# A change to a kernel

A Trainium2 kernel in raw Bass. Each change is traced through the code before it is run; then its result is given, and at the end why.

## The inputs

From the reference program:

~~~python
kernel_name = 'mk_conv_seq_d2_conv_nhwc128_r2_6e53fd'
~~~

The reference program's inputs, by name, type and shape:

~~~text
x: float32 [1, 256, 256, 64]
L0_conv_mask: float32 [1, 256, 256]
L0_conv_ln_w: float32 [64]
L0_conv_ln_b: float32 [64]
L0_conv_W_ap: float32 [64, 64]
L0_conv_b_ap: float32 [64]
L0_conv_W_ag: float32 [64, 64]
L0_conv_b_ag: float32 [64]
L0_conv_W_bp: float32 [64, 64]
L0_conv_b_bp: float32 [64]
L0_conv_W_bg: float32 [64, 64]
L0_conv_b_bg: float32 [64]
L0_conv_W_z: float32 [64, 64]
L0_conv_b_z: float32 [64]
L1_conv_ln1_w: float32 [64]
L1_conv_ln1_b: float32 [64]
L1_conv_left1: float32 [64, 64]
L1_conv_left2: float32 [64, 64]
L1_conv_right1: float32 [64, 64]
L1_conv_right2: float32 [64, 64]
L1_conv_ln2_w: float32 [64]
L1_conv_ln2_b: float32 [64]
L1_conv_out_w: float32 [64, 64]
L1_conv_gate: float32 [64, 64]
~~~

## The kernel

This version passes the check below. Parts that the changes do not touch are left out, as marked.

~~~python
from contextlib import ExitStack
import concourse.bass as bass
from concourse import mybir
F32 = mybir.dt.float32
BF16 = mybir.dt.bfloat16
ALU = mybir.AluOpType
ACT = mybir.ActivationFunctionType
P = 128
C = 64
N = 256
HALVES = N // P
EPS = 1e-5
ROOT_C = C ** 0.5
NEWTON = -0.375 ** 0.5
GUESS = 520673632.0
I32 = mybir.dt.int32
COLS = 8
STEPS = P // COLS
GRP = 16
GROUPS = P // GRP
CHUNKS = HALVES * GROUPS
CG = 8
GROUPS_C = C // CG
RING = 4
WORDS = 4
CHUNK_RING = 4
STAGED = 4
ONES = 1
START = 4
def after(n):
    return START + 1 + n
QUADRANTS = [("z", 0, 0), ("z", 1, 0), ("z", 0, 1), ("z", 1, 1),
             ("x", 0, 0), ("x", 1, 0), ("x", 1, 1), ("x", 0, 1),
             ("p", 1, 1), ("p", 1, 0), ("p", 0, 0), ("p", 0, 1)]
X_BASE, P_BASE, LAST_BASE, M_END = 4 * STEPS, 8 * STEPS, 11 * STEPS, 12 * STEPS
def step(m):
    kind, rh, ch = QUADRANTS[m // STEPS]
    return kind, rh, ch, COLS * (m % STEPS)
def chunk_of(k):
    gens = [(0, "rhs", "col", 0), (0, "lhs", "row", 0), (0, "lhs", "row", 1), (0, "rhs", "col", 1)]
    if k < 4 * CHUNKS:
        layer, op, kind, half = gens[k // CHUNKS]
        i = k % CHUNKS
    elif k < 6 * CHUNKS:
        layer, op, kind, half = 1, ("lhs", "rhs")[k % 2], "row", 1
        i = (k - 4 * CHUNKS) // 2
    else:
        layer, op, kind, half = 1, ("rhs", "lhs")[k // CHUNKS - 6], "row", 0
        i = k % CHUNKS
    return layer, op, kind, half, i % GROUPS, i // GROUPS
DIRECT = 2 * CHUNKS
K_END = 8 * CHUNKS
LOAD_OF = {}
# ... lines 54 to 60 left out
FIRST_OF = {}
LAST_OF = {}
# ... lines 63 to 65 left out
NEEDS = [2 * CHUNKS, 3 * CHUNKS, 4 * CHUNKS, 4 * CHUNKS, 6 * CHUNKS, 7 * CHUNKS, 8 * CHUNKS, 8 * CHUNKS]
RESTORED = {3: "lhs", 7: "rhs"}
UNITS = 2 * GROUPS_C
Z_LAGS = dict(load=-2, stats=0, centre=1, norm=3, low=4, turn_x=4, xt=5,
              col=5, store=6, project=5, gates=6, make=7)
X_LAGS = dict(turn=0, turn_out=0, mix=1, load=1, add=2, keep=3, stats=3, root=3, centre=4,
              norm=4, low=5, turn_x=6, xt=6, store=7, project=0, gates=0, make=1)
P_LAGS = dict(stats=0, root=0, centre=0, norm=1, turn=1, turn_out=2, mix=2, spread=-1,
              gate=1, gate_out=3, scale=3, load=3, residual=4, store=5, gate_load=-3, project=0, gates=1, make=1)
LATE_Z_LAGS = dict(Z_LAGS, norm=3, low=4, turn_x=5, xt=6, col=6, store=7)
LAGS = {
    "z": Z_LAGS,
    "last z": LATE_Z_LAGS,
    "z in contraction": LATE_Z_LAGS,
    "first of second half": dict(LATE_Z_LAGS, project=1, gates=1, make=2, load=-4),
    "second half": dict(LATE_Z_LAGS, project=1, gates=1, make=1, load=-4),
    "x with chunks": X_LAGS,
    "x in contraction": X_LAGS,
    "x every other tick": dict(X_LAGS, stats=4, root=4, centre=5, norm=5, low=6,
                               turn_x=7, xt=7, store=8),
    "p with chunks": P_LAGS,
    "p in contraction": dict(P_LAGS, gate_out=2, spread=0, gate_load=-3),
    "p alone": dict(P_LAGS, centre=1, norm=2, turn=2, turn_out=3, mix=3, spread=0, gate=2, gate_out=3, scale=4,
                    load=3, residual=4, store=5),
}
def schedule():
    ticks = []
    def tick(phase, m=None, halves=(), unit=None, spill=None):
        ticks.append((phase, m, tuple(halves), unit, spill))
    def contraction(q, steps={}, spills={}):
        for u in range(UNITS):
            tick("z in contraction", steps.get(u), unit=(q, u), spill=spills.get(u))
    for m in range(3 * STEPS):
        tick("z", m, [m])
    for m in range(3 * STEPS, Z_HALF):
        tick("last z", m)
    late = dict(zip((1, 3, 4, 6), range(Z_HALF, Z_LATE)))
    for i in range(8):
        tick("second half" if i else "first of second half", late.get(i), [48 + 2 * i, 49 + 2 * i], spill={4:(0,0,0),6:(0,0,1)}.get(i))
    contraction(0, dict(zip((0, 1, 2, 3, 5, 6, 8, 9), range(Z_LATE, 4 * STEPS))),
                {0:(0,0,2),2:(0,0,3),5: (0, 1, 0), 8: (0, 1, 1), 12: (0, 1, 2), 15: (0, 1, 3)})
    for n in range(STEPS):
        tick("x with chunks", X_BASE + n, [64 + 2 * n, 65 + 2 * n])
    contraction(1)
    for n in range(STEPS):
        tick("x with chunks", X_BASE + STEPS + n, [96 + 2 * n, 97 + 2 * n])
    contraction(2)
    for n in range(STEPS):
        tick("x in contraction", X_BASE + 2 * STEPS + n, unit=(3, n))
    for n in range(2 * STEPS):
        tick("x every other tick", X_BASE + 3 * STEPS + n // 2 if n % 2 == 0 else None,
             [128 + 2 * n, 129 + 2 * n], spill=(1, 0, (n - 20) // 3) if n in (20, 23, 26, 29) else None)
# ... lines 118 to 132 left out
Z_HALF, Z_LATE = 52, 56
OTHERS_AT = 5
ACT_LOADS = 3
OTHERS_GAP = 3
OTHERS_DONE = OTHERS_AT + 4 * OTHERS_GAP
TICKS = schedule()
T_END = len(TICKS)
STRETCHED = ('x with chunks',)
# ... lines 141 to 153 left out
                steps.setdefault((stage, at), []).append(m)
                of_half[(stage, "step", m)] = at
    return steps, halves, of_half
DUE_STEPS, DUE_HALVES, TICK_OF = due_stages()
for _q in range(3):
    _ahead = next(t for t, tick in enumerate(TICKS) if tick[3] == (_q, UNITS - 4))
    for _m in range(X_BASE + _q * STEPS, X_BASE + _q * STEPS + RING):
        DUE_STEPS[("load", TICK_OF[("load", "step", _m)])].remove(_m)
        DUE_STEPS.setdefault(("load", _ahead + (_q == 0)), []).append(_m)
def due(stage, t, kinds="zxp"):
    return [m for m in DUE_STEPS.get((stage, t), []) if step(m)[0] in kinds]
def due_halves(stage, t):
    return DUE_HALVES.get((stage, t), [])
def unit_at(t):
    return TICKS[t][3] if 0 <= t < T_END else None
POOL_MASKS = 3 * C // 4
MASK_FIRST = 22
def mask_by_vector(n):
    return n % 2 == 1
def mask_tick(n):
    return MASK_FIRST + min(n, 32) + max(0, n - 32) // 2
def masks_at(t, by_vector):
    return [n for n in range(POOL_MASKS) if mask_tick(n) == t and mask_by_vector(n) == by_vector]
def masks_through(n, by_vector):
    return sum(mask_by_vector(i) == by_vector for i in range(n + 1))
VECTOR_MASKS = {0: ("lhs", 1, 2), 1: ("lhs", 0, 2), 2: ("rhs", 0, 2)}
def together(h):
    return 4 * CHUNKS <= h // 2 < 6 * CHUNKS
def ring_before(n):
    return n - CHUNK_RING
def ring_uses(n):
    return (n - DIRECT) // CHUNK_RING + 1
def by_rows(m):
    return step(m)[0] == "x" or step(m)[1] == 1
def rows_through(m):
    return sum(by_rows(n) for n in range(m + 1))
def source_of(n):
    layer, _, kind, half, _, other = chunk_of(FIRST_OF[n])
    rh, ch = (half, other) if kind == "row" else (other, half)
    return QUADRANTS.index(("z" if layer == 0 else "x", rh, ch))
def load_tick(n):
    stored = TICK_OF[("store", "step", STEPS * (source_of(n) + 1) - 1)]
    if n < DIRECT + CHUNK_RING:
        return max(stored, TICK_OF[("store", "step", Z_LATE - 1)]) + 4+n-DIRECT
    free = TICK_OF[("project", 2 * LAST_OF[ring_before(n)] + 1)]
    return max(stored, free)
LOADS_AT = {}
for _n in sorted(FIRST_OF):
    LOADS_AT.setdefault(load_tick(_n), []).append(_n)
def count_groups():
    groups, before = 0, {}
    for _, _, halves, unit, _ in TICKS:
        for h in halves:
            before[h] = groups
        if unit and unit[1] % 2:
            groups += 1
    return before
GROUPS_BEFORE = count_groups()
def first_after_contraction(h):
    return GROUPS_BEFORE[h] != GROUPS_BEFORE.get(h - 2, 0)
def centre_on_pool(m):
    return m < P_BASE or m >= LAST_BASE
def by_newton(m):
    return m < X_BASE or m >= LAST_BASE
def newton_pair(m):
    return m // 2 if m < X_BASE else (m - LAST_BASE + X_BASE) // 2
def steps_of_pair(pair):
    m = 2 * pair
    return (m, m + 1) if m < X_BASE else (m - X_BASE + LAST_BASE, m - X_BASE + LAST_BASE + 1)
def low_on_pool(m):
    return m < X_BASE and (m<48 or m%2==1) or X_BASE <= m < P_BASE and (m % 2 == 1 or m >= X_BASE + 3 * STEPS)
LOWERED = [sum(low_on_pool(n) == low_on_pool(m) for n in range(m + 1)) for m in range(P_BASE)]
CENTRED = []
for _m in range(M_END):
    CENTRED.append(sum(centre_on_pool(n) == centre_on_pool(_m) for n in range(_m + 1)))
def triangle_layers(nc, x, mask, ln_w, ln_b, W_ap, b_ap, W_ag, b_ag, W_bp, b_bp, W_bg, b_bg,
# ... lines 230 to 232 left out
    xt_dram = [nc.dram_tensor(f"xt{n}", [HALVES, P, GROUPS, N, GRP], BF16).ap() for n in range(2)]
    xcol_dram = nc.dram_tensor("xcol", [HALVES, P, P, P], BF16).ap()
    x1_dram = nc.dram_tensor("x1", [N, N, C], F32).ap()
    spill_dram = [nc.dram_tensor(f"spill{n}", [P, HALVES, C, P], F32).ap() for n in range(2)]
    with ExitStack() as ctx:
        def sb(name, shape, dt=F32):
            return ctx.enter_context(nc.sbuf_tensor(name, shape, dt))
        def sem(name):
            return ctx.enter_context(nc.semaphore(name))
        operand = {"lhs": sb("lhs", [P, HALVES, C, P]), "rhs": sb("rhs", [P, HALVES, C, P])}
        quad = sb("quad", [P, P, C])
        lhs_0 = operand["lhs"][:, 0].rearrange("p c j -> p (c j)")
        quad_0 = quad[:, :, :].rearrange("p j c -> p (j c)")
        def quadrant(q):
            if q == 3:
                return lhs_0.rearrange("p (c b n) -> p c b n", c=C, b=2)
            if q == 7:
                return quad_0.rearrange("p (g j c) -> p j g c", g=GROUPS_C, c=CG)
            return (quad_0 if q < 4 else lhs_0).rearrange("p (j c) -> p j c", c=C)
        def operand_of(layer, op, kh):
            if layer == 1 and op == "lhs" and kh == 0:
                return quad_0.rearrange("p (c j) -> p c j", j=P)
            return operand[op][:, kh]
# ... lines 256 to 259 left out
        mask_kj, mask_ki = masks[:, 0], masks[:, 1]
# ... lines 261 to 287 left out
        banks = [ctx.enter_context(nc.psum_tensor(f"bank{n}", [P, 2, 512], F32)) for n in range(2)]
        ps_t = ctx.enter_context(nc.psum_tensor("ps_t", [P, COLS // 2, P], F32))
        mask_table = ps_t[:, :, :].rearrange("p (kh op) j -> p kh op j", op=2)
        ps_w = ctx.enter_context(nc.psum_tensor("ps_w", [P, COLS, C], F32))
# ... lines 292 to 294 left out
        ps_x = ctx.enter_context(nc.psum_tensor("ps_x", [P, 2, COLS, P], BF16))
# ... lines 296 to 298 left out
        def mixed_in(m):
            return ps_w2 if m < P_BASE and m % 2 else ps_w[:, :, :]
        def place_of_x(m):
            return m % 2 if m < X_BASE else 0
# ... lines 303 to 324 left out
        projected, gated, made = sem("projected"), sem("gated"), sem("made")
        masked_p, masked_v, masked_e = sem("masked_p"), sem("masked_v"), sem("masked_e")
# ... lines 327 to 331 left out
        def low_by(m):
            if m < 0:
                return low_v, START
            return low_p if low_on_pool(m) else low_v, START + LOWERED[m]
        def centred_by(m):
            if m < 0:
                return centred_v, START
            return centred_p if centre_on_pool(m) else centred_v, START + CENTRED[m]
        def newton_of(pair):
            return newton_p if 2 * pair < X_BASE else newton_b
        def centred_in(m):
            return words[:, m % WORDS] if m < P_BASE else xc[:, m % 2]
        def root_of(m):
            if by_newton(m):
                return newton_of(newton_pair(m))[:, 2 + m // 2 % 2, m % 2]
            return rstd[:, m % 2]
        scratch = quad[:, :, :].rearrange("p j c -> p (j c)")
        at = [0]
        def temp(rows, width):
            at[0] += width
            assert at[0] <= P * C
            return scratch[0:rows, at[0] - width:at[0]]
# ... lines 354 to 357 left out
        OWN_STAGED = X_BASE - STAGED
        def sig_both(s):
            return sig[:, s].rearrange("p c t -> p (c t)").rearrange("p (o c t) -> p o c t", o=2, c=C)
        def col_buffer(m):
            if m < OWN_STAGED:
                slot = (m // 2) % 2 + (2 if m >= Z_LATE else 0)
                return chunk[:, slot, P * COLS * (m % 2):P * COLS * (m % 2 + 1)]
            return cols_staged[m - OWN_STAGED]
# ... lines 366 to 382 left out
        PAIRED = X_BASE + 2 * STEPS + 1
        opair_2 = masks[:, 0].rearrange("p h n -> p (h n)").rearrange("p (n k) -> p n k", k=P)
        def opair_of(m):
            return opair_2 if PAIRED <= m < P_BASE and m % 2 else opair[:, :, :]
        def pairs_of_buffers(m):
            return 2 if PAIRED <= m < P_BASE else 1
        def gchunk_of(w):
            return gchunk if w < CHUNKS else chunk[:, w % 2]
        def column(v):
            return v.rearrange("(c a) -> c a", a=1)
        def row(v):
            return v.rearrange("(a c) -> a c", a=1)
        def set_loads(n):
            dst, wg, wv, bg, bv, layer = sets[n]
            todo = [(raw[n][:, 0:C], wg)]
            if wv is not None:
                todo.append((raw[n][:, C:2 * C], wv))
            if bg is not None:
                todo += [(bias_row[n][:, 0:C], row(bg)), (bias_row[n][:, C:2 * C], row(bv))]
            return todo
        def norm_loads(n):
            w, b = ((ln_w, ln_b), (ln1_w, ln1_b))[n]
            return [(norm_w[n], column(w)), (norm_b[n], column(b))]
        FIRST_SET, OTHER_SETS = 1, (0, 2, 3, 4)
# ... lines 407 to 417 left out
        FIRST_LOADED = 16 * len(first_loads)
        LOADED = 16 * (len(loads) + len(act_loads) + len(sp_loads) + len(loads_diag))
        def by_group(columns):
            return columns.rearrange("p (g j r) -> p j g r", g=GROUPS, r=GRP)
        def by_vector(columns):
            return columns.rearrange("p (j g r) -> p j g r", g=GROUPS, r=GRP)
        block = ctx.enter_context(nc.Block())
        @block.sync
        def _(sp):
            for s in x_stored:
                sp.sem_inc(s, 16)
            def load_x(m):
                kind, rh, ch, c0 = step(m)
                sp.wait_ge(*centred_by(m - RING))
                if m - RING >= X_BASE:
                    sp.wait_ge(x_stored[m % RING], 16 * ((m - RING - X_BASE) // RING + 2))
                if m == P_BASE:
                    for n in range(RING):
                        sp.wait_ge(x_stored[n], 16 * (4 * STEPS // RING + 1))
                src = x1_dram if kind == "p" else x3
                sp.dma_start(xin[:, m % RING], src[rh * P:(rh + 1) * P, ch * P + c0:ch * P + c0 + COLS, :]
                             ).then_inc(x_landed[m % RING], 16)
            def load_chunk(n):
                layer, _, kind, half, group, other = chunk_of(FIRST_OF[n])
                dst, landed = chunk[:, n % CHUNK_RING], chunk_landed[n % CHUNK_RING]
                if n < DIRECT + CHUNK_RING:
                    sp.wait_ge(projected, after(2 * CHUNKS - 1))
                    for b in range(4):
                        sp.wait_ge(col_stored[b], 16 * ((Z_LATE if n < DIRECT + 2 else OWN_STAGED) - 2 * STEPS) // 4)
                elif n >= DIRECT + CHUNK_RING:
                    sp.wait_ge(projected, after(2 * LAST_OF[ring_before(n)] + 1))
# ... lines 449 to 461 left out
            def load_gate(m):
                _, rh, ch, c0 = step(m)
                w = (m - P_BASE) // 2
                if w == 0:
                    for b in range(2):
                        sp.wait_ge(xt_stored[b], 16 * (rows_through(P_BASE - 1) // 4))
                if w == CHUNKS:
                    sp.wait_ge(projected, after(2 * K_END - 1))
                sp.wait_ge(gate_spread, after(w - 1 if w < CHUNKS else w - 2))
                sp.dma_start(gchunk_of(w).rearrange("p (g j r) -> p g j r", g=GROUPS, r=GRP),
                             xt_dram[1][rh, :, :, ch * P + c0:ch * P + c0 + GRP, :]
                             ).then_inc(gchunk_landed[w % 2], 16)
            def store_x(m):
                _, rh, ch, c0 = step(m)
                sp.wait_ge(added, after(m - X_BASE))
                sp.dma_start(x1_dram[rh * P:(rh + 1) * P, ch * P + c0:ch * P + c0 + COLS, :],
                             xin[:, m % RING]).then_inc(x_stored[m % RING], 16)
            def store_xt(m):
                kind, rh, ch, c0 = step(m)
                pair = m // 2
                sp.wait_ge(xt_done, after(m))
                sp.dma_start(xt_dram[kind == "x"][rh, :, :, ch * P + c0 - COLS:ch * P + c0 + COLS, :],
                             xt[:, pair % 2]).then_inc(xt_stored[pair % 2], 16)
            def store_cols(m):
                _, rh, _, c0 = step(m)
                sp.wait_ge(col_done, after(m))
                sp.dma_start(xcol_dram[rh, :, c0:c0 + COLS, :],
                             col_buffer(m).rearrange("p (j r) -> p j r", r=P)
                             ).then_inc(col_stored[m % 4], 16)
            def store_out(m):
                _, rh, ch, c0 = step(m)
                sp.wait_ge(summed, after(m - P_BASE))
                sp.dma_start(out3[rh * P:(rh + 1) * P, ch * P + c0:ch * P + c0 + COLS, :],
                             xin[:, m % RING]).then_inc(x_stored[m % RING], 16)
            def spill(layer, kh, part):
                if layer == 0:
                    if kh == 0:
                        last = 2 * C // 4 + C // 16 * (part + 1) - 1
                        sp.wait_ge(masked_p, masks_through(last, False))
                        sp.wait_ge(masked_e, masks_through(last, True))
                    else:
                        sp.wait_ge(masked_v, UNITS // 4 * (part + 1))
                else:
                    sp.wait_ge(made, after(2 * (NEEDS[4] - (0 if kh else CHUNKS)) - 1))
                cs = slice(C // 4 * part, C // 4 * (part + 1))
                sp.dma_start(spill_dram[layer][:, kh, cs, :],
                             operand["lhs" if layer == 0 else "rhs"][:, kh, cs, :]
                             ).then_inc(spilled[layer][kh], 16)
            def restore(layer, group):
                q = 2 if layer == 0 else 6
                if group == 0:
                    for kh in range(HALVES):
                        sp.wait_ge(spilled[layer][kh], 16 * 4)
                sp.wait_ge(contracted, after(GROUPS_C * q + group))
                cs = slice(CG * group, CG * (group + 1))
                sp.dma_start(operand["lhs" if layer == 0 else "rhs"][:, :, cs, :],
                             spill_dram[layer][:, :, cs, :]).then_inc(restored[group], 16)
            for m in range(RING):
# ... lines 520 to 553 left out
        def _(pool):
            g = nc.gpsimd
            for s in (centred_p, low_p, summed, var_done, rooted):
                pool.sem_inc(s, START)
            g.memset(ident[:, :], 0.0).then_inc(idents, 1)
            for w in (*w_out, w_pairs):
# ... lines 560 to 563 left out
            g.memset(ones_b[:, :], 1.0)
            pool.wait_ge(idents, 2)
            g.affine_select(out=ident[:, :], in_=ident[:, :], compare_op=ALU.not_equal, fill=1.0,
                            base=0, pattern=[[-1, P]], channel_multiplier=1).then_inc(idents, 1)
            chain = [0]
            def link(ins):
                chain[0] += 1
                ins.then_inc(prep_p, 1)
                pool.wait_ge(prep_p, chain[0])
            g.memset(fold, 0.0)
            g.memset(bias_at, 0.0)
# ... lines 575 to 577 left out
            link(g.memset(bias_at[:, ONES:ONES + 1], 1.0))
            pool.wait_ge(idents, 3)
            for h in range(2):
                last = g.tensor_scalar(fold_rows[:, 1:, h], ident[0:C, 1:C], ROOT_C, None, ALU.mult)
            link(last)
            link(g.memset(fold[0:1, 2:], -ROOT_C))
            def prepare_bias(n):
                if n == 0:
                    pool.wait_ge(loaded, LOADED)
                if n % 2 == 0:
                    link(g.tensor_copy(bz_part[n // 2], bz if n == 0 else bz_rest[n // 2 - 1]))
                else:
                    link(g.tensor_tensor(bz_rest[n // 2], bz if n == 1 else bz_rest[0], bz_part[n // 2],
                                         ALU.subtract))
                if n == 4:
                    for i in range(3):
                        last = g.tensor_copy(bz_rows[32 * i:32 * i + 1, :], bz_part[i][32 * i:32 * i + 1, :])
                    link(last)
            def mask_operand(n):
                kh, c = n // (C // 4) % 2, 4 * (n % (C // 4))
                op, table = ("rhs", mask_kj) if n < 2 * C // 4 else ("lhs", mask_ki)
                if n == 0:
                    pool.wait_ge(masks_turned, 1)
                if c == 0:
                    pool.wait_ge(made, after(CHUNKS * (n // (C // 4) + 1) - 1))
                part = operand[op][:, kh, c:c + 4, :]
                g.tensor_tensor(part, part, table[:, kh, 0:P].unsqueeze(1).broadcast_to([P, 4, P]),
                                ALU.mult).then_inc(masked_p, 1)
            def root(m):
                if m - 2 >= X_BASE:
                    pool.wait_ge(normed, after(m - 2))
                pool.wait_ge(stats_done, after(m))
                g.tensor_tensor(var[:, m % 2], stats[:, m % 4, :, 2], c_eps[:, :], ALU.add).then_inc(var_done, 1)
                pool.wait_ge(var_done, after(m - X_BASE))
                g.tensor_tensor(rstd[:, m % 2], var[:, m % 2], minus_half[:, :], ALU.pow
                                ).then_inc(rooted, 1)
            def centre(m):
                kind, _, _, c0 = step(m)
                h = m % 2
                pool.wait_ge(stats_done, after(m))
                if m - 2 >= P_BASE:
                    pool.wait_ge(turned, after(m - X_BASE - 2))
                elif m >= WORDS:
                    pool.wait_ge(x_turned, after(min(m - WORDS, P_BASE - 1) if m < P_BASE else P_BASE - 1))
                else:
                    pool.wait_ge(ones_put, 1)
                if m >= LAST_BASE:
                    g.tensor_tensor(xc[:, h].rearrange("p t (g c) -> p t g c", c=CG), quadrant(7)[:, c0:c0 + COLS],
                                    stats[:, m % 4, :, 1:2].unsqueeze(3).broadcast_to([P, COLS, GROUPS_C, CG]),
                                    ALU.subtract).then_inc(centred_p, 1)
                    return
                src, lo = (quadrant(4)[:, c0:c0 + COLS], 0) if kind == "p" else (xin[:, m % RING], 1)
                g.tensor_tensor(centred_in(m)[:, :, lo:], src[:, :, lo:],
                                stats[:, m % 4, :, 1:2].broadcast_to([P, COLS, C - lo]),
                                ALU.subtract).then_inc(centred_p, 1)
            def low(m):
                n = m % WORDS
                pool.wait_ge(normed, after(m))
                g.tensor_tensor(parts[:, n, :, 1:, 0], words[:, n, :, 1:], parts[:, n, :, 1:, 1],
                                ALU.subtract).then_inc(low_p, 1)
            def add_residual(m):
                pool.wait_ge(scaled, after(m - P_BASE))
                pool.wait_ge(x_landed[m % RING], 16 * (m // RING + 1))
                g.tensor_tensor(xin[:, m % RING], xin[:, m % RING], gt[:, m % 2], ALU.add
                                ).then_inc(summed, 1)
            for t in range(T_END):
                for m in due("low", t):
                    if low_on_pool(m):
                        low(m)
                for n in masks_at(t, False):
                    mask_operand(n)
                for m in due("centre", t):
# ... lines 650 to 659 left out
        def _(act):
# ... lines 661 to 670 left out
            def prepare_first():
                act.wait_ge(prep_p, 2)
                act.wait_ge(first_loaded, FIRST_LOADED)
                a.activation(put_bias[0][:, ONES:ONES + 1], norm_b[0], ACT.Copy)
                a.activation(scaled_w[FIRST_SET], raw[FIRST_SET], ACT.Copy, scale=norm_w[0]).then_inc(prep_a, 1)
            def keep_first():
                act.wait_ge(prep_pe, 1)
                a.activation(sets[FIRST_SET][0][:, 0, :], prep_ps[FIRST_SET], ACT.Copy).then_inc(prep_a, 1)
            def prepare_other(i):
                n = OTHER_SETS[i]
                if i == 0:
                    act.wait_ge(loaded, LOADED)
                    a.activation(put_bias[1][:, ONES:ONES + 1], norm_b[1], ACT.Copy)
                    a.activation(ln2[:, 0:1], ln2[:, 0:1], ACT.Copy, scale=ROOT_C)
                a.activation(scaled_w[n], raw[n], ACT.Copy, scale=norm_w[sets[n][5]]).then_inc(scaled_a, 1)
            def keep_other(i):
                n = OTHER_SETS[i]
                act.wait_ge(prep_pe, 2 + i)
                w = C if sets[n][2] is None else 2 * C
                a.activation(sets[n][0][:, 0, :], prep_ps[n][:, 0:w], ACT.Copy).then_inc(kept_a, 1)
            def keep_masks():
                act.wait_ge(prep_pe, 2 + len(OTHER_SETS))
                a.activation(mask_ki[:, 0, :], ps_t[:, 0:2, :].rearrange("p a b -> p (a b)"), ACT.Copy)
                a.activation(mask_ki[:, 1, :], ps_t[:, 2:4, :].rearrange("p a b -> p (a b)"), ACT.Copy
                             ).then_inc(masks_turned, 1)
                act.wait_ge(masks_turned, 1)
                a.activation(mask_table[:, :, 1, :], mask_kj[:, :, 0:P], ACT.Copy).then_inc(masks_turned, 1)
            def gates(h):
                s = h % 2
                act.wait_ge(projected, after(h))
                act.wait_ge(made, after(h - 2))
                if together(h):
                    v = banks[s][:, :, :].rearrange("p b (t o c) -> p o c (b t)", o=2, c=2 * C)
                    a.activation(sig_both(s), v[:, :, 0:C, :], ACT.Sigmoid).then_inc(gated, 1)
                    return
                v = banks[s][:, :, :].rearrange("p b (t c) -> p c (b t)", c=2 * C)
                a.activation(sig[:, s], v[:, 0:C, :], ACT.Sigmoid).then_inc(gated, 1)
            def put_bias_of(m):
                act.wait_ge(added, after(m - X_BASE - 2))
                a.activation(mixed_in(m), bz.unsqueeze(1).broadcast_to([P, COLS, C]), ACT.Copy).then_inc(biased, 1)
            def turn_out(m):
                o = m - X_BASE
# ... lines 713 to 738 left out
            def col_out(m):
                act.wait_ge(x_turned, after(m))
                if 2 * STEPS <= m - 4 < Z_LATE - 4:
                    act.wait_ge(col_stored[m % 4], 16 * ((m - 4 - 2 * STEPS) // 4 + 1))
                elif m < 2 * STEPS + 4:
                    act.wait_ge(projected, after(m - 4))
                a.activation(col_buffer(m).rearrange("p (j r) -> p j r", r=P), ps_x[:, m % 2], ACT.Copy
                             ).then_inc(col_done, 1)
            def gate_out(m):
                n, h = m - P_BASE, m % 2
                act.wait_ge(gate_mm, after(n))
                act.wait_ge(summed, after(n - 2))
                if n < 2:
                    act.wait_ge(x_turned, after(P_BASE - 1))
                a.activation(gt[:, h], ps_g[h], ACT.Sigmoid).then_inc(gate_sig, 1)
            def spread_gate(m):
                w = (m - P_BASE) // 2
                act.wait_ge(gchunk_landed[w % 2], 16 * (w // 2 + 1))
                act.wait_ge(gate_mm, after(2 * w - 3))
                if w == 1:
                    act.wait_ge(mixed, after(4 * STEPS - 1))
                a.activation(by_vector(gspread[w % 2]), by_group(gchunk_of(w)), ACT.Copy).then_inc(gate_spread, 1)
# ... lines 761 to 814 left out
        def _(dve):
            v = nc.vector
            for s in (stats_done, rooted_z, centred_v, normed, low_v, made, added, scaled):
                dve.sem_inc(s, START)
            v.memset(words[:, :, :, 0:1], 1.0).then_inc(ones_put, 1)
            dve.wait_ge(idents, 3)
            v.tensor_copy(ident_b[:, :], ident[:, :]).then_inc(basics, 1)
            def keep_first():
                w = sets[FIRST_SET][0]
                dve.wait_ge(prep_a, 2)
                v.tensor_tensor(w[:, 1, :], prep_ps[FIRST_SET], w[:, 0, :], ALU.subtract).then_inc(ready, 1)
            def keep_other(i):
                n = OTHER_SETS[i]
                w = C if sets[n][2] is None else 2 * C
                dve.wait_ge(kept_a, i + 1)
                if i == len(OTHER_SETS) - 1:
                    dve.wait_ge(prep_p, 10)
                v.tensor_tensor(sets[n][0][:, 1, :], prep_ps[n][:, 0:w], sets[n][0][:, 0, :],
                                ALU.subtract).then_inc(ready, 1)
            def make(h):
# ... lines 835 to 846 left out
                dve.wait_ge(gated, after(h))
                if h // 2 == 4 * CHUNKS:
                    dve.wait_ge(turned, after(3 * STEPS - 1))
                if together(h):
                    v0 = GRP * group + h % 4 * (COLS // 2)
                    for o, name in enumerate(("lhs", "rhs")):
                        ps = banks[s][:, :, :].rearrange("p b (t o c) -> p o c (b t)", o=2, c=2 * C)
                        last = v.tensor_tensor(operand_of(1, name, other)[:, :, v0:v0 + COLS // 2],
                                               ps[:, o, C:2 * C, :], sig_both(s)[:, o], ALU.mult)
                    last.then_inc(made, 1)
                    return
                dst = operand_of(layer, op, other)[:, :, GRP * group + COLS * s:GRP * group + COLS * (s + 1)]
                ps = banks[s][:, :, :].rearrange("p b (t c) -> p c (b t)", c=2 * C)
                v.tensor_tensor(dst, ps[:, C:2 * C, :], sig[:, s], ALU.mult).then_inc(made, 1)
            def mask_operand(n):
                kh, c = n // (C // 4) % 2, 4 * (n % (C // 4))
                op, of = ("rhs", 1) if n < 2 * C // 4 else ("lhs", 0)
                if n == min(i for i in range(POOL_MASKS) if mask_by_vector(i)):
                    dve.wait_ge(masks_turned, 2)
                dve.wait_ge(made, after(CHUNKS * (n // (C // 4) + 1) - 1))
                part = operand[op][:, kh, c:c + 4, :]
                v.tensor_tensor(part, part, mask_table[:, kh, of].unsqueeze(1).broadcast_to([P, 4, P]),
                                ALU.mult).then_inc(masked_e, 1)
            def mask_unit(q, u):
                op, low_kh, high_kh = VECTOR_MASKS[q]
                table, half = (mask_ki, P * (q == 1)) if op == "lhs" else (mask_kj, P)
                dve.wait_ge(made, after(2 * NEEDS[q] - 1))
                dve.wait_ge(masks_turned, 1)
                part = operand[op][:, low_kh:high_kh, CG // 2 * u:CG // 2 * (u + 1), :]
                if q == 0:
                    v.tensor_tensor(part[:, 0], part[:, 0], mask_table[:, low_kh, 0].unsqueeze(1).broadcast_to(
                        [P, CG // 2, P]), ALU.mult).then_inc(masked_v, 1)
                    return
                v.tensor_tensor(part, part, table[:, low_kh:high_kh, half:half + P].unsqueeze(2).broadcast_to(
                    [P, high_kh - low_kh, CG // 2, P]), ALU.mult).then_inc(masked_v, 1)
            def statistics(m):
                kind, _, _, c0 = step(m)
                h = m % 2
                dve.wait_ge(*centred_by(m - 4))
                if m - 4 < X_BASE or m - 4 >= LAST_BASE:
                    dve.wait_ge(rooted_z, after(newton_pair(m - 4)))
                elif m - 4 < LAST_BASE:
                    dve.wait_ge(var_done, after(m - 4 - X_BASE))
                if kind == "z":
                    dve.wait_ge(x_landed[m % RING], 16 * (m // RING + 1))
                if kind == "x":
# ... lines 893 to 905 left out
                last.then_inc(stats_done, 1)
            unfinished, other_since = [], [True]
            def root(pair, n):
                count = 9 * pair
                minus_var, term = (newton_of(pair)[:, i] for i in range(2))
                result = newton_of(pair)[:, 2 + pair % 2]
                if n == 0:
                    dve.wait_ge(rooted_z, after(pair - 1))
                    dve.wait_ge(stats_done, after(steps_of_pair(pair)[1]))
                    if 2 * pair == X_BASE:
                        dve.wait_ge(quad_done, after(8 * GROUPS_C - 1))
                    v.tensor_scalar(minus_var, stats[:, 2 * (pair % 2):2 * (pair % 2) + 2, :, 2],
                                    C * EPS, NEWTON, ALU.add, ALU.mult).then_inc(newton, 1)
                if n == 1:
                    dve.wait_ge(newton, count + 1)
                    v.tensor_scalar(guess[:, :, :].bitcast(I32), minus_var.bitcast(I32), -0.5, GUESS, ALU.mult, ALU.add
                                    ).then_inc(newton, 1)
                if n in (2, 7):
                    dve.wait_ge(newton, count + n)
                    v.tensor_tensor(term, minus_var, guess[:, :, :], ALU.mult).then_inc(newton, 1)
                if n == 3:
                    dve.wait_ge(newton, count + 3)
                    v.tensor_tensor(square[:, :, :], term, guess[:, :, :], ALU.mult).then_inc(newton, 1)
                if n == 4:
                    dve.wait_ge(newton, count + 4)
                    v.tensor_tensor(term, term, guess[:, :, :], ALU.mult).then_inc(newton, 1)
                if n == 5:
                    dve.wait_ge(newton, count + 5)
                    v.scalar_tensor_tensor(term, term, -1.25 / NEWTON, square[:, :, :], ALU.add, ALU.mult
                                           ).then_inc(newton, 1)
                if n == 6:
                    dve.wait_ge(newton, count + 6)
                    v.scalar_tensor_tensor(guess[:, :, :], term, 1.875, guess[:, :, :], ALU.add, ALU.mult
                                           ).then_inc(newton, 1)
                if n == 8:
                    dve.wait_ge(newton, count + 8)
                    v.scalar_tensor_tensor(term, term, -0.5 / NEWTON, guess[:, :, :], ALU.mult, ALU.mult
                                           ).then_inc(newton, 1)
                if n == 9:
                    dve.wait_ge(newton, count + 9)
                    dve.wait_ge(normed, after(steps_of_pair(pair)[0] - 3))
                    v.scalar_tensor_tensor(result, term, 1.5, guess[:, :, :], ALU.add, ALU.mult
                                           ).then_inc(rooted_z, 1)
            def root_next():
                pair, n = unfinished.pop()
                root(pair, n)
                other_since[0] = False
                if n < 9:
                    unfinished.append((pair, n + 1))
            def root_in_gap():
                if unfinished and other_since[0]:
                    root_next()
                other_since[0] = True
            def add(m):
                dve.wait_ge(mixed, after(m - X_BASE))
                dve.wait_ge(x_landed[m % RING], 16 * (m // RING + 1))
                v.tensor_tensor(xin[:, m % RING], xin[:, m % RING], mixed_in(m), ALU.add
                                ).then_inc(added, 1)
            def centre(m):
                kind, _, _, c0 = step(m)
                h = m % 2
                if m - 2 >= P_BASE:
                    dve.wait_ge(turned, after(m - X_BASE - 2))
                else:
                    dve.wait_ge(x_turned, after(P_BASE - 1))
                dve.wait_ge(stats_done, after(m))
                src, lo = (quadrant(4)[:, c0:c0 + COLS], 0) if kind == "p" else (xin[:, m % RING], 1)
                v.tensor_tensor(centred_in(m)[:, :, lo:], src[:, :, lo:],
                                stats[:, m % 4, :, 1:2].broadcast_to([P, COLS, C - lo]),
                                ALU.subtract).then_inc(centred_v, 1)
            def normalise(m):
                h, lo = m % 2, 0 if m >= P_BASE else 1
                dve.wait_ge(*centred_by(m))
                dve.wait_ge(*((rooted_z, after(newton_pair(m))) if by_newton(m) else (rooted, after(m - X_BASE))))
                v.tensor_tensor(centred_in(m)[:, :, lo:], centred_in(m)[:, :, lo:],
                                root_of(m).unsqueeze(2).broadcast_to([P, COLS, C - lo]),
                                ALU.mult).then_inc(normed, 1)
            def low(m):
                n = m % WORDS
                dve.wait_ge(normed, after(m))
                v.tensor_tensor(parts[:, n, :, 1:, 0], words[:, n, :, 1:], parts[:, n, :, 1:, 1],
                                ALU.subtract).then_inc(low_v, 1)
            def scale(m):
                n, h = m - P_BASE, m % 2
                dve.wait_ge(gate_sig, after(n))
                dve.wait_ge(mixed, after(m - X_BASE))
                v.tensor_tensor(gt[:, h], ps_w[:, :, :], gt[:, h], ALU.mult).then_inc(scaled, 1)
            for t in range(T_END):
                halves = due_halves("make", t)
# ... lines 995 to 1053 left out
        def _(pe):
# ... lines 1055 to 1058 left out
            def prepare(n):
                w = C if sets[n][2] is None else 2 * C
                dst = prep_ps[n][:, 0:w]
                mm(dst, fold, scaled_w[n], start=True, stop=False)
                last = mm(dst, put_bias[sets[n][5]], raw[n], start=False, stop=sets[n][3] is None)
                if sets[n][3] is not None:
                    last = mm(dst, bias_at, bias_row[n], start=False, stop=True)
                return last
            def prepare_first():
                pe.wait_ge(prep_p, 4)
                pe.wait_ge(prep_a, 1)
                pe.wait_ge(first_loaded, FIRST_LOADED)
                prepare(FIRST_SET).then_inc(prep_pe, 1)
            def prepare_other(i):
                pe.wait_ge(scaled_a, i + 1)
                if i == 0:
                    pe.wait_ge(loaded, LOADED)
                else:
                    pe.wait_ge(ready, 1 + i)
                prepare(OTHER_SETS[i]).then_inc(prep_pe, 1)
            def turn_masks():
                pe.wait_ge(ready, 1 + len(OTHER_SETS))
                for kh in range(HALVES):
                    for ih in range(HALVES):
                        last = nc.tensor.transpose(ps_t[:, 2 * kh + ih, :],
                                                   mask_kj[:, ih, kh * P:(kh + 1) * P], ident[:, :])
                last.then_inc(prep_pe, 1)
            def project(h):
# ... lines 1087 to 1098 left out
                else:
                    n = LOAD_OF[k]
                    pe.wait_ge(chunk_landed[n % CHUNK_RING], 16 * ring_uses(n))
                    buf = chunk[:, n % CHUNK_RING]
                pe.wait_ge(made, after(h - 2))
                if first_after_contraction(h):
                    pe.wait_ge(quad_done, after(GROUPS_BEFORE[h] - 2 + s))
                if together(h):
                    ps = banks[s][:, :, :].rearrange("p b (t c) -> p (b t) c", c=4 * C)
                    for n in range(COLS // 2):
                        vec = h % 4 * (COLS // 2) + n
                        x_vec = buf.rearrange("p (j r) -> p j r", r=GRP)[:, :, vec]
                        mm(ps[:, n, :], x_vec, w_both[:, 0].rearrange("p o c -> p (o c)"), start=True, stop=False)
                        last = mm(ps[:, n, :], x_vec, w_both[:, 1].rearrange("p o c -> p (o c)"),
                                  start=False, stop=True)
                    last.then_inc(projected, 1)
                    return
                w = (w_lhs if op == "lhs" else w_rhs)[layer]
                ps = banks[s][:, :, :].rearrange("p b (t c) -> p (b t) c", c=2 * C)
                for n in range(COLS):
                    vec = COLS * s + n
                    if CHUNKS <= k < DIRECT:
                        x_vec = buf[:, group, :, vec]
                    elif kind == "row":
                        x_vec = buf.rearrange("p (j r) -> p j r", r=GRP)[:, :, vec]
                    else:
                        x_vec = buf.rearrange("p (j r) -> p j r", r=P)[:, vec, :]
                    mm(ps[:, n, :], x_vec, w[:, 0, :], start=True, stop=False)
                    last = mm(ps[:, n, :], x_vec, w[:, 1, :], start=False, stop=True)
                last.then_inc(projected, 1)
            def contract(q, u):
                e, part = GROUPS_C * q + u // 2, u % 2
                if u == 0:
                    pe.wait_ge(made, after(2 * NEEDS[q] - 1))
                if q == 0:
                    pe.wait_ge(masked_p, masks_through(2 * C // 4 + u, False))
                    pe.wait_ge(masked_e, masks_through(2 * C // 4 + u, True))
                if q in VECTOR_MASKS:
                    pe.wait_ge(masked_v, UNITS * q + u + 1)
                if part == 0:
                    if q in RESTORED:
                        pe.wait_ge(restored[u // 2], 16 * (1 + q // 4))
                    pe.wait_ge(quad_done, after(e - 2))
                bank = banks[(u // 2) % 2][:, :, :].rearrange("p b (c j) -> p (b c) j", j=P)
                for n in range(CG // 2 * part, CG // 2 * (part + 1)):
                    c = u // 2 * CG + n
                    for kh in range(HALVES):
                        last = mm(bank[:, n], operand_of(q // 4, "lhs", kh)[:, c, :], operand["rhs"][:, kh, c, :],
                                  start=kh == 0, stop=kh == HALVES - 1)
                if part == 1:
                    last.then_inc(contracted, 1)
            def turn(m):
# ... lines 1151 to 1167 left out
            def mix(m):
# ... lines 1169 to 1171 left out
                if m < P_BASE:
# ... lines 1173 to 1178 left out
                    if o < 2:
                        mm(mixed_in(m), ones_b[:, :],
                           bz_rows[:, :].unsqueeze(1).broadcast_to([P, COLS, C]), start=True, stop=True)
                    else:
                        pe.wait_ge(biased, o - 1)
# ... lines 1184 to 1186 left out
                for n in range(COLS // 2):
                    last = mm(mixed_in(m)[:, 2 * n:2 * n + 2, :], opair_of(m)[:, n, :], w[:, :],
                              start=layer == 1, stop=True,
                              skip_group_check=layer == 0)
                last.then_inc(mixed, 1)
            def turn_x(m):
                h = m % 2
                pe.wait_ge(*low_by(m))
                pe.wait_ge(xt_done, after(m - 2 if m < X_BASE else m - 1))
                pe.wait_ge(col_done, after(m - 2 if m < X_BASE else X_BASE - 1))
                for n in range(COLS):
                    last = nc.tensor.transpose(ps_x[:, place_of_x(m), n, :],
                                               parts[:, m % WORDS, n].rearrange("p c a -> p (c a)"),
                                               ident_b[:, :])
                last.then_inc(x_turned, 1)
            def gate_product(m):
                n, h = m - P_BASE, m % 2
                if n < 2:
                    pe.wait_ge(xt_done, after(P_BASE - 1))
                    pe.wait_ge(added, after(4 * STEPS - 1))
                pe.wait_ge(gate_spread, after(n // 2))
                pe.wait_ge(gate_sig, after(n - 2))
                for c in range(COLS):
                    x_vec = gspread[(n // 2) % 2].rearrange("p (j r) -> p j r", r=P)[:, COLS * h + c, :]
                    mm(ps_g[h][:, c, :], x_vec, w_gate[:, 0, :], start=True, stop=False)
                    last = mm(ps_g[h][:, c, :], x_vec, w_gate[:, 1, :], start=False, stop=True)
                last.then_inc(gate_mm, 1)
# ... lines 1214 to 1245 left out
_INS = ['x', 'L0_conv_mask', 'L0_conv_ln_w', 'L0_conv_ln_b', 'L0_conv_W_ap', 'L0_conv_b_ap',
# ... lines 1247 to 1250 left out
_OUTS = [((1, 256, 256, 64), 'float32')]
def kernel(**inputs):
# ... lines 1253 to 1258 left out
    for name in _INS:
        a = _np.ascontiguousarray(inputs[name])
        arrays[f"in_{name}_dram"] = a
        args.append(nc.dram_tensor(f"in_{name}_dram", a.shape, _mybir.dt.from_np(a.dtype), kind="ExternalInput").ap())
    for i, (shape, dtype) in enumerate(_OUTS):
        dt = _mybir.dt.from_np(_np.dtype(dtype))
        args.append(nc.dram_tensor(f"out_{i}_dram", shape, dt, kind="ExternalOutput").ap())
# ... lines 1266 to 1270 left out
~~~

## The check

Each version is built for the chip and then run in the instruction-level simulator with its race detector on. The run must end, and the outputs must be finite and agree with the reference within bounds. A version can fail by a data race, a semaphore race, a deadlock, NaN or inf, wrong values, a read of memory that it has not written, or a refusal by the build. The simulator fills memory that was never written with NaN and refuses most reads of bytes that still belong to an earlier tile. The race detector takes semaphore waits and drains, with what follows from them, as order. Queue order serves between TensorE's matmuls and transposes, except in the row-tile case below; on another engine it does not order a compute instruction's write after an earlier compute instruction's read, whatever the distance. It also counts as data races, when nothing orders them, two engines on one PSUM bank and 32-partition quadrant, reads included; two matmuls from different row tiles of one tiling mode into one bank and quadrant; and two Pool instructions in which different Q7 cores both read or both write the same 16 partitions, the cores being counted from each operand's start partition. A wait on an engine's compute instruction covers its earlier compute instructions. Most reads of SBUF or PSUM bytes last written under another tensor's name are refused, padding included.

## Change 1, to the kernel above

~~~diff
--- before.py
+++ after.py
@@ -99,7 +99,7 @@
         tick("z", m, [m])
     for m in range(3 * STEPS, Z_HALF):
         tick("last z", m)
-    late = dict(zip((1, 3, 4, 6), range(Z_HALF, Z_LATE)))
+    late = dict(zip((1, 3, 5, 7), range(Z_HALF, Z_LATE)))
     for i in range(8):
         tick("second half" if i else "first of second half", late.get(i), [48 + 2 * i, 49 + 2 * i], spill={4:(0,0,0),6:(0,0,1)}.get(i))
     contraction(0, dict(zip((0, 1, 2, 3, 5, 6, 8, 9), range(Z_LATE, 4 * STEPS))),
~~~

### Trace

1. The single hunk changes the keys of `late` from (1, 3, 4, 6) to (1, 3, 5, 7). Steps 54 and 55 move one tick later within the eight "second half" ticks. Their stages touch `xin`, `words`/`parts`, `ps_x`, `col_buffer` (in `chunk`), and the semaphores `x_turned`, `col_done`, `col_stored`, `xt_done`. No wait value, shape or operand is edited.

2. Tick numbers. "z" is ticks 0–47, "last z" 48–51, second half 52–59 (halves 48+2i, 49+2i), and contraction 0 starts at tick 60 with steps 56, 57, 58, 59 at 60–63. Steps 52–55 sat at 53, 55, 56, 58 and now sit at 53, 55, 57, 59.

3. `due_stages` and the engine loops are partly left out. The reading stage tick = step tick + lag is taken from the `LAGS` tables.

4. Stage ticks, with second-half lags load −4, stats 0, centre 1, norm 3, low 4, turn_x 5, xt/col 6, store 7:
- step 53: load 51, stats 55, centre 56, norm 58, low 59, turn_x 60, col 61, store 62
- step 54: load 53, stats 57, centre 58, norm 60, low 61, turn_x 62, col 63, store 64
- step 55: load 55, stats 59, centre 60, norm 62, low 63, turn_x 64, col 65, store 66
- step 56 (load −2): load 58, stats 60, centre 61, norm 63, low 64, turn_x 65, col 66, store 67

Every stage still rises with m, so the counts `after(m)` keep their meaning.

5. Can `load_x` stall? It waits on `centred_by(m - RING)`. Load 54 (tick 53) needs centre 50 (tick 51), load 55 (55) needs centre 51 (52), load 58 (60) needs centre 54 (58), and load 59 (61) needs centre 55 (60). All producers lie in earlier ticks.

6. Does the Newton root finish in time? `normalise` waits on `rooted_z` for pair 27 (steps 54, 55), on the same vector queue. The root starts after stats 55 (tick 59) and norm 54 is due at 60. That slack was 56+3−58 = 1 tick and is now 57+3−59 = 1 tick. Pair 26 keeps 56−55 = 1.
Pair 28 needs `rooted_z` of pair 27 and stats 57 (tick 61). By norm 54 at tick 60, pair 27 has been issued. `statistics(58)` at tick 62 waits on pair 27, which is satisfied.

7. Is `words[:, m % WORDS]` reused too early? `centre` waits `x_turned >= after(m - WORDS)`. Centre 55 (60) needs turn_x 51 (56), centre 56 (61) needs turn_x 52 (58), and centre 57 (62) needs turn_x 53 (60). Centre 58 (63) needs turn_x 54, now at 62, and centre 59 (64) needs turn_x 55, now at 64.
The last is a same-tick wait from Pool on TensorE. turn_x 55 waits on `low_by(55)`, which `low_on_pool` puts on Pool at tick 63, ahead of centre 59. It also waits on `xt_done`/`col_done` of step 53 (tick 61). turn_x 55 needs nothing from centre 59.

8. Could TensorE work ahead of turn_x 55 in tick 64 depend on centre 59? `contract(0, 4)` waits on `masked_p`/`masked_e` through n = 36. `mask_tick(36)` = 22+32+2 = 56, which is long issued. It also waits on `masked_v` and `quad_done`. No vector instruction ahead of these needs centre 59, whose norm is at tick 66. No cycle appears in the printed lines.

9. `ps_x[:, m % 2]`: turn_x 56 (65) waits on `col_done` of step 54 (63), and turn_x 57 (66) on that of step 55 (65). `col_out(55)` waits on `x_turned` of 55 and `col_stored[3]` from store 51 (tick 58). The waits order each reuse.

10. Chunk loads. `load_tick` takes the maximum with `TICK_OF[("store","step",55)]`, now 66 instead of 65, plus 4+n−DIRECT, so loads fall at ticks 70–73 at the earliest. For the first two loads `load_chunk` waits `col_stored[b] >= 16*(56-32)//4` = 96, all issued by tick 66. The others wait 16·28//4 = 112, which needs store 59 at 63+7 = 70, earlier than tick 72. The first consumer is "x with chunks" at tick 76. Where the source quadrant's store is later, the tick is unchanged.

11. Steps 56–59 write `chunk` slots 2 and 3, apart from the slots 0/1 of steps 52–55. Their ticks and waits are untouched.

12. Spills (0,0,0) and (0,0,1) at ticks 56 and 58 wait on masks through n = 35 and 39 (mask ticks 55, 57). These ticks are unchanged. Load 55 now precedes them on SP, and load 56 at tick 58 needs only centre 52 (54).

13. Only issue positions move, and every reuse traced is closed by an unchanged wait on an earlier or independent producer. The riskiest access is centre 59 writing `words[:, 3]`, closed by `pool.wait_ge(x_turned, after(min(m - WORDS, ...)))`. The residual risk is a deadlock from same-tick order in the omitted loops. A pass is expected.

Verdict before the run: it passes the check (chance of passing: 85 in 100).

### Result

The version failed with a semaphore race.

~~~text
SemaphoreRace: SP (I-311) waits for semaphore $134 col_stored3 >= 96, which can be met by SP (I-288) (incremented it to 96) and also by SP (I-304) (incremented it to 112): on hardware the wait may pass after either.
~~~

## Trying a fix

`store_cols(55)` raises `col_stored[3]` to 96 (I-288) and `store_cols(59)` to 112 (I-304). The wait for 96 (I-311) belongs to the first `load_chunk`. The new key 7 moves step 55 to tick 59 and its store to 66, so `load_tick` moves the first load from 69 to 70. There the store of step 59 (63 + 7) precedes it. That increment is then ordered neither after the wait nor after step 55's. Formerly the wait at 69 stood before it. The third load likewise moves from 71 to 72, the tick of step 60's store, although it waits for 112 on `col_stored[0]`. A repair must place both waits before those stores; a smaller offset in `load_tick` does so for both.

~~~diff
--- before.py
+++ after.py
@@ -195,5 +195,5 @@
     stored = TICK_OF[("store", "step", STEPS * (source_of(n) + 1) - 1)]
     if n < DIRECT + CHUNK_RING:
-        return max(stored, TICK_OF[("store", "step", Z_LATE - 1)]) + 4+n-DIRECT
+        return max(stored, TICK_OF[("store", "step", Z_LATE - 1)]) + 3+n-DIRECT
     free = TICK_OF[("project", 2 * LAST_OF[ring_before(n)] + 1)]
     return max(stored, free)
~~~

The four loads return to ticks 69 to 72. The first wait for 96 precedes the store of step 59 at 70, and the first wait for 112 precedes the store of step 60 at 72. Step 55 is stored at 66, so the wait at 69 has its producer already issued and should not deadlock. The later keys of `late` stay. The remaining risk is another order in the left-out loops that the moved steps 54 and 55 disturb, hidden so far by this message. Chance of passing: 88 in 100.

The patched version passed the check.

The run confirms that the patch cures the fault with steps 54 and 55 still late; it was not run on a chip. It gives up one tick between store 55 and the first load's wait. "A repair must place both waits before those stores" is false: a `col_stored` wait in `store_cols` could order the stores instead. The message bears out that store 59 came before the first load's wait. The order within tick 72 is a guess at left-out loops, and no run showed a fault there.

## Why change 1 failed

The rule comes from the Trainium skill, "DMA: Bandwidth & Descriptors": when two DMAs in flight share a semaphore, the later one's increments can fill the earlier one's count. Only issue order protected the lines before, since `col_out(59)` has no `col_stored` wait: `m - 4 < Z_LATE - 4` fails. On a chip too (not run) the wait can pass before store 55 has finished, and the second load writes `chunk` slot 1, from which store 55 reads. If the wait passes that early, only packets of both DMAs in one ring would here put the later write after the earlier read; the load's own DMA lines are left out, so that is not shown here.

The trace in hindsight. Step 10 went wrong. It had both numbers: loads "fall at ticks 70–73" and "store 59 at 63+7 = 70". It closed the wait for 96 with "all issued by tick 66". That shows that the wait can be met, not that it can be met by store 55 alone. Comparing the first load's tick before and after the change with store 59's fixed tick would have shown the margin gone.

Step 11 is true of the ticks and waits of steps 56–59, but it did not see that the load's wait moved relative to their stores. Step 12's "now precedes" is inexact: load 55 was at tick 54 and preceded the spills already. Step 13's "every reuse traced is closed" does not hold for `chunk` slot 1, whose guard on `col_stored[3]` could be met too early.

To carry over. When a schedule change moves a wait on a DMA semaphore, directly or through a derived tick such as `load_tick`, list the next DMA that increments the same semaphore. Check whether the engine that waits still issues it behind the wait, or whether it is itself ordered after the earlier DMA's completion; either is enough.
